# A change to a kernel

A Trainium2 kernel in raw Bass. Each change is traced through the code before it is run; then its result is given, and at the end why.

## The inputs

From the reference program:

~~~python
kernel_name = 'mk_adj_preln_d1_adj_256_747664'
_drawn_inputs = setup_inputs
def setup_inputs(seed: int = 0):
    np.random.seed(seed)
    _w = jnp.asarray
    def _rec_inputs():
        import jax
        import jax.numpy as jnp
        _gk = jax.random.key(seed)
        x = -0.0005207 + 1.001 * jax.random.normal(jax.random.fold_in(_gk, 1), (8192, 256), jnp.float32)
        _a = jax.random.bernoulli(jax.random.fold_in(_gk, 2), 0.00195312, (8192, 8192))
        _a = jnp.logical_or(_a, jnp.swapaxes(_a, -1, -2))
        _a = jnp.logical_or(_a, jnp.eye(8192, dtype=bool))
        adj = _a.astype(jnp.int32)
        return x, adj
    x, adj = _rec_inputs()
    def _L0_gnn_setup():
        import jax, jax.numpy as jnp
        import numpy as np
        N, D, H = (8192, 256, 128)
        NEG_BIG = -1000000000.0
        LEAKY_SLOPE = 0.01
        key = jax.random.key(seed)
        ks = jax.random.split(key, 6)
        inlayer = jax.random.normal(ks[0], (N, D), jnp.float32)
        inlayer2 = jax.random.normal(ks[1], (N, D), jnp.float32)
        adj_mat = jax.random.randint(ks[2], (N, N), 0, 2, jnp.int32)
        W = jax.random.uniform(ks[3], (H, D), jnp.float32, -1.0, 1.0) * np.float32(np.sqrt(6.0 / (D + H)))
        b = jnp.zeros((H,), jnp.float32)
        w1 = jax.random.uniform(ks[4], (H,), jnp.float32, -1.0, 1.0) * np.float32(np.sqrt(6.0 / (H + 1)))
        b1 = jnp.zeros((1,), jnp.float32)
        w2 = jax.random.uniform(ks[5], (H,), jnp.float32, -1.0, 1.0) * np.float32(np.sqrt(6.0 / (H + 1)))
        b2 = jnp.zeros((1,), jnp.float32)
        return {'inlayer': inlayer, 'inlayer2': inlayer2, 'adj_mat': adj_mat, 'W': W, 'b': b, 'w1': w1, 'b1': b1, 'w2': w2, 'b2': b2}
    _L0_gnn_all = _L0_gnn_setup()
    _L0_gnn_in = {k: v for k, v in _L0_gnn_all.items() if k in ('inlayer2', 'W', 'b', 'w1', 'b1', 'w2', 'b2', )}
    del _L0_gnn_all
    return {
        "x": x,
        "adj": adj,
        "L0_gnn_inlayer2": _L0_gnn_in["inlayer2"],
        "L0_gnn_W": _L0_gnn_in["W"],
        "L0_gnn_b": _L0_gnn_in["b"],
        "L0_gnn_w1": _L0_gnn_in["w1"],
        "L0_gnn_b1": _L0_gnn_in["b1"],
        "L0_gnn_w2": _L0_gnn_in["w2"],
        "L0_gnn_b2": _L0_gnn_in["b2"],
    }
def setup_inputs(seed=0):
    import zlib
    import numpy as np
    out = dict(_drawn_inputs(seed))
    spreads = {'L0_gnn_b': (0.0, 0.657)}
    factors = {}
    for name, (base, spread) in spreads.items():
        noise = np.random.default_rng([zlib.crc32(name.encode()), seed]).standard_normal(out[name].shape)
        drawn = base * np.exp(spread * noise) if base else spread * noise
        out[name] = jnp.asarray(drawn.astype(out[name].dtype))
    for name, factor in factors.items():
        out[name] = (out[name] * factor).astype(out[name].dtype)
    return out
~~~

## The kernel

This version passes the check below. Parts that the changes do not touch are left out, as marked.

~~~python
from contextlib import ExitStack
import concourse.bass as bass
from concourse import mybir
ALU = mybir.AluOpType
ACT = mybir.ActivationFunctionType
AX = mybir.AxisListType
F32 = mybir.dt.float32
F16 = mybir.dt.float16
BF16 = mybir.dt.bfloat16
I32 = mybir.dt.int32
P = 128
B = 32
Q = P // B
SLOPE = 0.01
EPS = 1e-5
H_SCALE = 2.0 ** 11
W_SCALE = 2.0 ** 15
M_SCALE = 2.0 ** 17
def graph_attention(nc, x, adj, inlayer2, W, b, w1, b1, w2, b2, out):
    N, D = x.shape
    HID = W.shape[0]
    ROWS = N // P
    CHUNK = 4096
    NCH = N // CHUNK
    CQ = CHUNK // Q
    MC = CQ // B
    TS = 8
    NS = ROWS // TS
    SC = MC // TS
    SQ = TS * B
    DV = D + 1
    DVP = D + 32
# ... lines 33 to 36 left out
    AS = 2
# ... lines 38 to 43 left out
    with ExitStack() as ctx:
        def sb(name, shape, dt):
            return ctx.enter_context(nc.sbuf_tensor(name, shape, dt))
        def sem(name):
            return ctx.enter_context(nc.semaphore(name))
        H = sb("H", [P, ROWS, 2, DVP], F16)
        b_word = sb("b_word", [P, NCH * CQ], F32)
# ... lines 51 to 54 left out
        wgt = sb("wgt", [P, NCH, Q, CQ], F32)
        wT = sb("wT", [P, 4, TS, P], F32)
# ... lines 57 to 66 left out
        same = sb("same", [P, B], F32)
        w12 = sb("w12", [P, 2], F32)
        b_col = sb("b_col", [P, 1], F32)
        b12 = sb("b12", [1, 2], F32)
# ... lines 71 to 78 stand in the diff
        low = sb("low", [P, ROWS], F32)
        var_eps = sb("var_eps", [P, ROWS], F32)
        neg_mul = sb("neg_mul", [P, ROWS], F32)
        D_neg = sb("D_neg", [P, ROWS], F32)
        x_sum = sb("x_sum", [P, AS * TS], F32)
        neg_mean = sb("neg_mean", [P, AS * TS], F32)
        square_sum = sb("square_sum", [P, AS * TS], F32)
        minus_half = sb("minus_half", [P, TS], F32)
        rstd = sb("rstd", [P, ROWS], F32)
        D_big = sb("D_big", [P, ROWS], F32)
        D_inv = sb("D_inv", [P, ROWS], F32)
        D_parts = sb("D_parts", [P, ROWS, 2], F16)
# ... lines 91 to 97 stand in the diff
        row0_mask = [[rp[:, 0, :], rp[:, 1, :], acc_room, rp[:, 0, :]], [rp[:, 1, :], rp[:, 0, :], rp[:, 1, :], rp[:, 0, :]]]
        small = ctx.enter_context(nc.psum_tensor("small", [P, 2, 512], F32))
        t_ps = small[:, 0, :]
        hm_ps = small[:, 0, 0:D]
        cst_ps = small[:, 0, 0:2]
# ... lines 103 to 109 stand in the diff
            return words.bitcast(F16).rearrange("p (n e) -> p n e", e=2)[:, :, 0]
        wT_words = wT[:, :, :, :].rearrange("p a t i -> p (a t i)")
        w_hi = upper_half(wT_words).rearrange("p (a t i) -> p a t i", a=4, t=TS)
        w_lo = lower_half(wT_words).rearrange("p (a t i) -> p a t i", a=4, t=TS)
# ... lines 114 to 123 left out
        def in2_stage(k):
            slot = wgt[:, k // 2, :, :].rearrange("p g n -> p (g n)") if k < 4 else \
                adj_sb[:, (k - 4) // 2, :].bitcast(F32)
            return slot[:, (k % 2) * TS * D:(k % 2 + 1) * TS * D].rearrange("p (t d) -> p t d", d=D)
        def x_stage(k):
            strip_room = H[:, TS * k:TS * (k + 1), :, :].rearrange("p t a d -> p (t a d)").bitcast(F32)
            return strip_room[:, RAW:RAW + TS * D].rearrange("p (t d) -> p t d", d=D)
# ... lines 131 to 134 left out
        V = h_f32[:, 1, :, :].rearrange("p t d -> p (t d)").rearrange(
# ... lines 136 to 138 left out
        f_cols = wgt[:, 1, 0:2, :].rearrange("p g n -> p (g n)")
        b_f32 = wgt[:, 1, 2:4, :].rearrange("p g n -> p (g n)")
        w_loaded = sem("w_loaded")
        biases_loaded = sem("biases_loaded")
# ... lines 143 to 148 stand in the diff
        b_rep_ready = sem("b_rep_ready")
        pick_ready = sem("pick_ready")
# ... lines 151 to 153 left out
        u_ready = sem("u_ready")
# ... lines 155 to 165 left out
        b_ps_ready = sem("b_ps_ready")
        b_ready = sem("b_ready")
# ... lines 168 to 178 stand in the diff
        neg_mean_ready = sem("neg_mean_ready")
        square_var_ready = sem("square_var_ready")
        var_ready = sem("var_ready")
# ... lines 182 to 184 left out
        hi_ready = sem("hi_ready")
        lo_ready = sem("lo_ready")
        hi_act_ready = sem("hi_act_ready")
        lo_dve_ready = sem("lo_dve_ready")
        D_column_ready = sem("D_column_ready")
        h_sum_done = sem("h_sum_done")
        h_sum_ready = sem("h_sum_ready")
        h_mean_ps_ready = sem("h_mean_ps_ready")
        adj_loaded = [sem(f"adj_loaded{c}") for c in range(NCH)]
        m_ready = sem("m_ready")
        p_ready = sem("p_ready")
        t_ready = sem("t_ready")
        mm_done = sem("mm_done")
        x_loaded = [sem(f"x_loaded{i}") for i in range(2)]
        fin_step = sem("fin_step")
        scaled = sem("scaled")
# ... lines 201 to 204 left out
        def row_tiles(eng, body, ahead=0):
            body(0, 0, 0)
            for v in range(ahead):
                body(2 * v + 1, 1, v)
                body(2 * v + 2, 0, v + 1)
            with eng.Fori(ahead, ROWS // 2 - 1) as v:
                body(2 * v + 1, 1, v)
                body(2 * v + 2, 0, v + 1)
# ... lines 213 to 218 stand in the diff
                eng.dma_start(stage[B * q:B * (q + 1), :, :], source[k // SC, k % SC, q]).then_inc(signal, 16)
        def load_adj(eng, I, c, quadrants=(0, 2, 1, 3)):
            for q in quadrants:
                eng.dma_start(adj_sb[B * q:B * (q + 1), c, :].rearrange("r (g n) -> r g n", g=Q),
                              adj_q[I, c, q]).then_inc(adj_loaded[c], 16)
        def load_in2(eng, first, end, quadrants):
            for k in range(first, end):
                load_strip(eng, in2_stage(k), in2_q, k, in2_loaded[k], quadrants)
        def load_x(eng, first, end, quadrants):
            for k in range(first, end):
                load_strip(eng, x_stage(k), x_q, k, xs_loaded[k], quadrants)
# ... lines 230 to 239 stand in the diff
        @block.sync
        def _(sp):
            sp.dma_start(W_sb[:, :], W).then_inc(w_loaded, 16)
# ... lines 243 to 248 stand in the diff
            for i in range(2):
                sp.dma_start(x_res[:, i, :], x_rows[i]).then_inc(x_loaded[i], 16)
# ... lines 251 to 257 stand in the diff
                        sp.dma_start(out_rows[I - 2], o_sb[:, par, :]).then_inc(o_stored[par], 16)
                        sp.dma_start(x_res[:, par, :], x_rows[I]).then_inc(x_loaded[par], 16)
            row_tiles(sp, body, ahead=1)
            for i in range(2):
                sp.wait_ge(o_ready, ROWS - 1 + i)
                sp.dma_start(out_rows[ROWS - 2 + i], o_sb[:, i, :]).then_inc(o_stored[i], 16)
            for i in range(2):
                sp.wait_ge(o_stored[i], 16 * ROWS // 2)
        @block.gpsimd
        def _(pool):
            nc.gpsimd.memset(ident[:, :], 0.0).then_inc(zeroed, 1)
            nc.gpsimd.memset(minus_half[:, :], -0.5).then_inc(zeroed, 1)
# ... lines 270 to 280 stand in the diff
                else:
                    pool.wait_ge(var_ready, k - AS + 1)
                nc.gpsimd.tensor_tensor(rstd[:, at], var_eps[:, at], minus_half[:, :], ALU.pow).then_inc(rstd_ready, 1)
            def scale_D():
                pool.wait_ge(D_exp, 1)
# ... lines 286 to 289 left out
            def affine(k):
                at = slice(TS * k, TS * (k + 1))
                pool.wait_ge(rstd_ready, rstd_order.index(k) + 1)
                nc.gpsimd.tensor_tensor(h_mul[:, at], rstd[:, at], D_big[:, at], ALU.mult).then_inc(h_mul_ready, 1)
                if k < AS:
                    pool.wait_ge(neg_mean_ready, k + 1)
                    pool.wait_ge(h_mul_ready, k + 1)
                    nc.gpsimd.tensor_tensor(h_add[:, at], neg_mean[:, at], h_mul[:, at],
                                            ALU.mult).then_inc(h_affine_ready, 1)
                else:
# ... lines 300 to 307 stand in the diff
                nc.gpsimd.tensor_copy(H[:, TS * k:TS * (k + 1), :, D],
# ... lines 309 to 315 stand in the diff
                pool.wait_ge(o_stored[par], 16 * half)
                pool.wait_ge(scaled, I + 1)
                pool.wait_ge(x_loaded[par], 16 * half + 16)
                nc.gpsimd.tensor_tensor(x_res[:, par, :], o_raw[:, par, :], x_res[:, par, :],
                                        ALU.add).then_inc(pool_step, 1)
                nc.gpsimd.tensor_scalar(o_sb[:, par, :], h_mean[:, :], no_nb[:, par:par + 1], None,
                                        ALU.mult).then_inc(pool_step, 1)
# ... lines 323 to 343 stand in the diff
        def _(act):
            act.dma_start(b_col[:, :], b.rearrange("(h o) -> h o", o=1)).then_inc(biases_loaded, 16)
            act.dma_start(b12[:, 0:1], b1.rearrange("(h o) -> h o", o=1)).then_inc(biases_loaded, 16)
            act.dma_start(b12[:, 1:2], b2.rearrange("(h o) -> h o", o=1)).then_inc(biases_loaded, 16)
            first_loads(act, (2, 3))
            def f_to_sbuf(c):
# ... lines 350 to 365 stand in the diff
                                     scale=M_SCALE).then_inc(m_ready, 1)
            def scale_rows(I, par, half):
                act.wait_ge(fin_step, 3 * I + 3)
                if not is_row(I, 0):
                    act.wait_ge(o_ready, I - 1)
                nc.scalar.activation(o_raw[:, par, :], acc[:, par, 0:D], ACT.Copy,
                                     scale=r_den[:, par:par + 1]).then_inc(scaled, 1)
            def values(n):
                act.wait_ge(h_affine_ready, n // 2 + 1)
                if n == HR - 1:
# ... lines 376 to 382 stand in the diff
                    nc.scalar.activation(h_slot(n)[:, t, :], x_stage(n // 2)[:, j % TS, :], ACT.Relu,
                                         scale=h_mul[:, j:j + 1], bias=h_add[:, j:j + 1]).then_inc(h_ready, 1)
            def high_of_values(n):
                act.wait_ge(h_ready, HALF * (n + 1))
                nc.scalar.copy(H[:, HALF * n:HALF * (n + 1), 0, 0:D], h_slot(n)).then_inc(hi_act_ready, 1)
            def x_pass(n, k, func, accum, **kw):
                if n >= HALF:
                    act.wait_ge(x_passes, n - HALF + 1)
                t = n % TS
                nc.scalar.activation(o_room[:, n % HALF, :], x_stage(k)[:, t, :], func,
                                     accum_out=accum[:, TS * k + t:TS * k + t + 1], **kw).then_inc(x_passes, 1)
# ... lines 394 to 472 stand in the diff
                scale_rows(ROWS - 2 + i, i, ROWS // 2 - 1)
        @block.vector
        def _(dve):
            steps = [0]
            def then_wait(ins):
                steps[0] += 1
                ins.then_inc(dve_step, 1)
                dve.wait_ge(dve_step, steps[0])
# ... lines 481 to 500 left out
            for a in range(Q):
                nc.vector.tensor_scalar(V[:, :, B * a:B * (a + 1)].rearrange("p m (o v) -> p m o v", o=2),
# ... lines 503 to 508 stand in the diff
            turn_in2(1)
# ... lines 510 to 518 left out
            def chunk_f(c):
                at = slice(c * ROWS // NCH, (c + 1) * ROWS // NCH)
                dve.wait_ge(f_rows_ready, c + 1)
                dve.wait_ge(in2T_ready, 2 * SC)
                then_wait(nc.vector.transpose(f_cols[:, c * CQ:(c + 1) * CQ], f_rows[:, c * CQ:(c + 1) * CQ]))
                then_wait(nc.vector.tensor_copy(f_col[:, at, :], f_cols[:, c * CQ:(c + 1) * CQ].rearrange(
                    "p (j o v) -> p j o v", o=2, v=B // 2)[:, :, :, 0]))
# ... lines 526 to 575 stand in the diff
                then_wait(nc.vector.tensor_scalar(upper_half(words), upper_half(values), W_SCALE, None, ALU.mult))
# ... lines 577 to 599 stand in the diff
                                        ALU.is_equal).then_inc(fin_step, 1)
            def finish_1(I, par, half):
                dve.wait_ge(fin_step, 3 * I + 1)
                nc.vector.tensor_tensor(den[:, par:par + 1], acc[:, par, D:DV], no_nb[:, par:par + 1],
                                        ALU.add).then_inc(fin_step, 1)
# ... lines 605 to 667 stand in the diff
                def next_weights(g, c):
                    if c == 0:
                        weights(I, g, 1)
                    elif not is_row(I, ROWS - 1):
                        weights(I + 1, g, 0)
                for u in range(NS):
                    c, g = divmod(u, Q)
                    if g == 0:
# ... lines 676 to 680 left out
                        if u == 4:
                            finish_previous(finish_2)
                    else:
                        next_weights(g, c)
# ... lines 685 to 695 stand in the diff
            for step in (finish_0, finish_1, finish_2):
                step(ROWS - 1, 1, ROWS // 2 - 1)
        @block.tensor
        def _(pe):
            pe.wait_ge(w_loaded, 3 * 16)
            pe.wait_ge(w_rep_ready, 1)
            for m in range(FM):
                mm = pe.matmul(U_ps[:, 2 * m:2 * (m + 1)], W_rep[:, m, :, :], w12[:, :],
# ... lines 704 to 709 left out
            def f_of_strip(k):
                pe.wait_ge(in2T_ready, 2 * (k + 1))
                for m in range(FM):
                    mm = pe.matmul(rp[:, k // SC, SQ * (k % SC):SQ * (k % SC + 1)], V[:, m, :], in2T[:, k % 2, m, :],
                                   start=(m == 0), stop=(m == FM - 1))
                mm.then_inc(f_done, 1)
            def b_exponents(c):
                pe.wait_ge(f_rows_ready, c + 1)
                for n in range(2):
                    mm = pe.matmul(rp[:, c, n * 512:(n + 1) * 512], f2_of[:, :],
                                   f_rows[:, c * CQ + n * 512:c * CQ + (n + 1) * 512], start=True, stop=True)
                mm.then_inc(b_ps_ready, 1)
            pe.wait_ge(u_ready, Q)
# ... lines 723 to 773 stand in the diff
    import concourse.bacc as bacc
# ... lines 775 to 785 left out
~~~

## The check

Each version is built for the chip and then run in the instruction-level simulator with its race detector on. The run must end, and the outputs must be finite and agree with the reference within bounds. A version can fail by a data race, a semaphore race, a deadlock, NaN or inf, wrong values, a read of memory that it has not written, or a refusal by the build. The simulator fills memory that was never written with NaN and refuses most reads of bytes that still belong to an earlier tile.

## Change 1, to the kernel above

~~~diff
--- before.py
+++ after.py
@@ -71,8 +71,7 @@
         ones = sb("ones", [P, P], F32)
         cst = sb("cst", [P, 2], F32)
         f_col = sb("f_col", [P, ROWS, 2], F32)
-        stats = sb("stats", [P, ROWS, 6], F32)
-        mv = sb("mv", [P, ROWS, 2], F32)
+        stats = sb("stats", [P, ROWS, 3], F32)
         tiny = sb("tiny", [P, 8], F32)
         f2_rel = sb("f2_rel", [P, ROWS], F32)
         t_row = sb("t_row", [P, ROWS], F32)
@@ -91,7 +90,7 @@
         D_inv_parts = sb("D_inv_parts", [P, ROWS, 2], F16)
         h_mul = sb("h_mul", [P, ROWS], F32)
         h_add = sb("h_add", [P, ROWS], F32)
-        h_sum = sb("h_sum", [2, D], F32)
+        h_sum = sb("h_sum", [P, D], F32)
         rp = ctx.enter_context(nc.psum_tensor("rp", [P, 2, CQ], F32))
         acc = ctx.enter_context(nc.psum_tensor("acc", [P, 2, 512], F32))
         acc_room = acc[:, :, :].rearrange("p a n -> p (a n)")
@@ -103,7 +102,7 @@
         U_ps = small[:, 1, 0:2 * FM]
         fm_ps = small[0:1, 1, 256:256 + P]
         F_ps = small[:, 1, 384:385]
-        hs_ps = small[0:2, 1, 0:D]
+        hs_ps = small[:, 1, 0:D]
         def upper_half(words):
             return words.bitcast(BF16).rearrange("p (n e) -> p n e", e=2)[:, :, 1]
         def lower_half(words):
@@ -143,6 +142,7 @@
         in2_loaded = [sem(f"in2_loaded{i}") for i in range(NS)]
         xs_loaded = [sem(f"xs_loaded{i}") for i in range(NS)]
         zeroed = sem("zeroed")
+        hs_zeroed = sem("hs_zeroed")
         ident_ready = sem("ident_ready")
         quads_ready = sem("quads_ready")
         ones_ready = sem("ones_ready")
@@ -168,11 +168,11 @@
         low_ready = sem("low_ready")
         t_ps_ready = sem("t_ps_ready")
         c_exp = sem("c_exp")
-        packed = sem("packed")
         D_exp = sem("D_exp")
         D_scaled = sem("D_scaled")
         h_mul_ready = sem("h_mul_ready")
         neg_mul_ready = sem("neg_mul_ready")
+        D_high_ready = sem("D_high_ready")
         D_parts_ready = sem("D_parts_ready")
         stats_ready = sem("stats_ready")
         x_passes = sem("x_passes")
@@ -213,6 +213,25 @@
             body(ROWS - 1, 1, ROWS // 2 - 1)
         def is_row(I, n):
             return type(I) is int and I == n
+        two_rows = ((0, 0, 0), (0, 1, 0), (0, 2, 0), (0, 3, 0), (0, 0, 1), (0, 1, 1), (1, 0, 0), (1, 1, 0),
+                    (1, 2, 0), (1, 3, 0), (0, 2, 1), (0, 3, 1), (1, 0, 1), (1, 1, 1), (1, 2, 1), (1, 3, 1))
+        strip_order = ((0, 0), (0, 1), (0, 2), (0, 3), (1, 0), (1, 1), (1, 2), (0, 4),
+                       (1, 3), (0, 5), (1, 4), (1, 5), (0, 6), (0, 7), (1, 6), (1, 7))
+        def first_two(I):
+            return is_row(I, 0) or is_row(I, 1)
+        def nth_part(I, g, c):
+            return two_rows.index((I, g, c)) + 1 if first_two(I) else 8 * I + (Q * c + g + 1)
+        def nth_strip(I, k):
+            return strip_order.index((I, k)) + 1 if first_two(I) else 8 * I + (k + 1)
+        def wgt_slot(I, c):
+            return I if first_two(I) else c
+        def wT_slot(I, k):
+            return (nth_strip(I, k) - 1) % 4 if first_two(I) else k % 4
+        def wait_high(eng, n):
+            if n % 4 == 0:
+                eng.wait_ge(hi_ready, n // 4 + 1)
+            else:
+                eng.wait_ge(hi_act_ready, n - n // 4)
         block = ctx.enter_context(nc.Block())
         def load_strip(eng, stage, source, k, signal, quadrants):
             for q in quadrants:
@@ -230,10 +249,7 @@
         def first_loads(eng, quadrants):
             load_in2(eng, 0, 4, quadrants)
             load_x(eng, 0, 1, quadrants)
-            load_in2(eng, 4, 6, quadrants)
-            load_x(eng, 1, 2, quadrants)
-            load_in2(eng, 6, 8, quadrants)
-            load_x(eng, 2, 4, quadrants)
+            load_in2(eng, 4, 8, quadrants)
         def first_adj(eng, c, quadrants):
             eng.wait_ge(in2T_ready, 2 * (6 + 2 * c))
             load_adj(eng, 0, c, quadrants)
@@ -243,6 +259,7 @@
             sp.dma_start(w12[:, 0:1], w1.rearrange("(h o) -> h o", o=1)).then_inc(w_loaded, 16)
             sp.dma_start(w12[:, 1:2], w2.rearrange("(h o) -> h o", o=1)).then_inc(w_loaded, 16)
             first_loads(sp, (0, 1))
+            load_x(sp, 1, 4, (0, 1))
             first_adj(sp, 0, (0, 1))
             load_x(sp, 4, 8, (0, 1))
             first_adj(sp, 1, (0, 1))
@@ -251,7 +268,7 @@
             def body(I, par, half):
                 for n in range(NS):
                     if n % Q == Q - 1 and not is_row(I, ROWS - 1):
-                        sp.wait_ge(m_ready, 8 * I + (n + 1))
+                        sp.wait_ge(m_ready, nth_part(I, Q - 1, n // Q))
                         load_adj(sp, I + 1, n // Q)
                     if n == NS - 1 and not (is_row(I, 0) or is_row(I, 1)):
                         sp.wait_ge(o_ready, I - 1)
@@ -270,11 +287,11 @@
             pool.wait_ge(zeroed, 2)
             nc.gpsimd.affine_select(out=ident[:, :], in_=ident[:, :], compare_op=ALU.not_equal, fill=1.0, base=0,
                                     pattern=[[-1, P]], channel_multiplier=1).then_inc(ident_ready, 1)
-            rstd_order = (0, 2, 3, 1, 4, 5, 6, 7)
+            rstd_order = (0, 2, 1, 3, 4, 5, 6, 7)
             def rstds(k):
                 at = slice(TS * k, TS * (k + 1))
                 if k < AS:
-                    pool.wait_ge(x_passes, TS * (AS + k + 1))
+                    pool.wait_ge(x_passes, 2 * TS * (k + 1))
                     nc.gpsimd.tensor_scalar(var_eps[:, at], square_sum[:, at], 1.0 / D, EPS, ALU.mult,
                                             ALU.add).then_inc(square_var_ready, 1)
                     pool.wait_ge(square_var_ready, k + 1)
@@ -300,8 +317,18 @@
                     nc.gpsimd.tensor_tensor(neg_mul[:, at], rstd[:, at], D_neg[:, at], ALU.mult).then_inc(neg_mul_ready, 1)
                     pool.wait_ge(neg_mul_ready, k - AS + 1)
                     pool.wait_ge(h_mul_ready, k + 1)
-                    nc.gpsimd.tensor_tensor(h_add[:, at], mv[:, at, 0], neg_mul[:, at],
+                    nc.gpsimd.tensor_tensor(h_add[:, at], stats[:, at, 1], neg_mul[:, at],
                                             ALU.mult).then_inc(h_affine_ready, 1)
+            def parts_of_D():
+                pool.wait_ge(D_exp, 2)
+                nc.gpsimd.tensor_copy(D_parts[:, :, 0], D_big[:, :]).then_inc(D_high_ready, 1)
+                nc.gpsimd.tensor_copy(D_inv_parts[:, :, 0], D_inv[:, :]).then_inc(D_high_ready, 1)
+                pool.wait_ge(D_high_ready, 1)
+                nc.gpsimd.tensor_tensor(D_parts[:, :, 1], D_big[:, :], D_parts[:, :, 0],
+                                        ALU.subtract).then_inc(D_parts_ready, 1)
+                pool.wait_ge(D_high_ready, 2)
+                nc.gpsimd.tensor_tensor(D_inv_parts[:, :, 1], D_inv[:, :], D_inv_parts[:, :, 0],
+                                        ALU.subtract).then_inc(D_parts_ready, 1)
             def D_column(k):
                 pool.wait_ge(h_ready, TS * (k + 1))
                 pool.wait_ge(D_parts_ready, 1)
@@ -309,7 +336,7 @@
                                       D_parts[:, TS * k:TS * (k + 1), :]).then_inc(D_column_ready, 1)
             def low_of_values(n):
                 pool.wait_ge(h_ready, HALF * (n + 1))
-                pool.wait_ge(hi_ready, n // 2 + 1)
+                wait_high(pool, n)
                 nc.gpsimd.tensor_tensor(H[:, HALF * n:HALF * (n + 1), 1, 0:D], h_slot(n),
                                         H[:, HALF * n:HALF * (n + 1), 0, 0:D], ALU.subtract).then_inc(lo_ready, 1)
             def finish(I, par, half):
@@ -323,21 +350,40 @@
                 pool.wait_ge(pool_step, 2 * I + 2)
                 nc.gpsimd.tensor_tensor(o_sb[:, par, :], o_sb[:, par, :], x_res[:, par, :],
                                         ALU.add).then_inc(o_ready, 1)
-            for k in (0, 2, 3, 1):
-                rstds(k)
+            rstds(0)
+            rstds(2)
+            rstds(1)
             scale_D()
-            for k in range(4):
-                affine(k)
+            affine(0)
+            affine(1)
+            parts_of_D()
             low_of_values(0)
+            D_column(0)
+            rstds(3)
+            affine(2)
             rstds(4)
+            D_column(1)
+            affine(3)
+            low_of_values(2)
             affine(4)
-            D_column(0)
-            for k in range(1, NS):
-                low_of_values(2 * k)
-                if k + 4 < NS:
-                    rstds(k + 4)
-                    affine(k + 4)
-                D_column(k)
+            rstds(5)
+            D_column(2)
+            low_of_values(4)
+            affine(5)
+            low_of_values(6)
+            D_column(3)
+            rstds(6)
+            rstds(7)
+            D_column(4)
+            low_of_values(8)
+            affine(6)
+            D_column(5)
+            low_of_values(10)
+            affine(7)
+            D_column(6)
+            low_of_values(12)
+            D_column(7)
+            low_of_values(14)
             pool.wait_ge(h_mean_done, 1)
             row_tiles(pool, finish, ahead=1)
         @block.scalar
@@ -350,16 +396,21 @@
                 act.wait_ge(f_done, SC * (c + 1))
                 nc.scalar.copy(f_rows[:, c * CQ:(c + 1) * CQ], rp[:, c, :]).then_inc(f_rows_ready, 1)
             def b_of_chunk(c):
-                act.wait_ge(b_ps_ready, c + 1)
+                act.wait_ge(b_ps_ready, 2 - c)
                 nc.scalar.activation(b_f32[:, c * CQ:(c + 1) * CQ], rp[:, c, :], ACT.Exp, scale=1.0 - SLOPE,
                                      bias=tiny[:, 3:4]).then_inc(b_ready, 1)
             def mask_part(I, g, c):
-                if not is_row(I, 0):
-                    act.wait_ge(p_ready, 8 * I + (Q * c + g - 7))
-                if is_row(I, 0) and c == 0 and g < 2:
-                    act.wait_ge(b_ready, g + 1)
-                if is_row(I, 0) and Q * c + g >= 3:
-                    act.wait_ge(p_ready, (1, 2, 4, 5, 6)[Q * c + g - 3])
+                n = Q * c + g
+                if is_row(I, 0) and n < 2:
+                    act.wait_ge(b_ready, 2 - g)
+                if is_row(I, 0) and n >= 3:
+                    act.wait_ge(p_ready, nth_part(0, *((0, 0), (1, 0), (3, 0), (0, 1), (1, 1))[n - 3]))
+                if is_row(I, 1):
+                    act.wait_ge(p_ready, 1)
+                if is_row(I, 2):
+                    act.wait_ge(p_ready, nth_part(1, g, c))
+                if not (first_two(I) or is_row(I, 2)):
+                    act.wait_ge(p_ready, 8 * I + (n - 7))
                 act.wait_ge(adj_loaded[c], 16 * Q * (I + 1))
                 place = row0_mask[c][g] if is_row(I, 0) else mask[:, c, g * CQ:(g + 1) * CQ]
                 nc.scalar.activation(place, adj_sb[:, c, g * CQ:(g + 1) * CQ], ACT.Relu,
@@ -376,7 +427,7 @@
                     act.wait_ge(x_passes, 2 * TS * AS)
                 if n >= HR:
                     m = n - HR
-                    act.wait_ge(hi_act_ready if m % 2 else hi_ready, m // 2 + 1)
+                    wait_high(act, m)
                     act.wait_ge(lo_dve_ready if m % 2 else lo_ready, m // 2 + 1)
                 for t in range(HALF):
                     j = HALF * n + t
@@ -394,79 +445,96 @@
             def sums(k):
                 act.wait_ge(xs_loaded[k], 64)
                 for t in range(TS):
-                    x_pass(TS * k + t, k, ACT.Copy, x_sum)
-                act.wait_ge(x_passes, TS * (k + 1))
+                    x_pass(2 * TS * k + t, k, ACT.Copy, x_sum)
+                act.wait_ge(x_passes, 2 * TS * k + TS)
                 nc.scalar.mul(neg_mean[:, TS * k:TS * (k + 1)], x_sum[:, TS * k:TS * (k + 1)],
                               -1.0 / D).then_inc(neg_mean_ready, 1)
             def squares(k):
                 act.wait_ge(neg_mean_ready, k + 1)
                 for t in range(TS):
-                    x_pass(TS * (AS + k) + t, k, ACT.Square, square_sum, bias=neg_mean[:, TS * k + t:TS * k + t + 1])
+                    x_pass(2 * TS * k + TS + t, k, ACT.Square, square_sum, bias=neg_mean[:, TS * k + t:TS * k + t + 1])
             sums(0)
-            sums(1)
+            load_x(act, 1, 2, (2, 3))
+            squares(0)
+            load_x(act, 2, 3, (2, 3))
+            load_x(act, 3, 4, (2, 3))
             f_to_sbuf(0)
             first_adj(act, 0, (2, 3))
             load_x(act, 4, 5, (2, 3))
-            squares(0)
+            sums(1)
             f_to_sbuf(1)
+            squares(1)
             load_x(act, 5, 6, (2, 3))
-            squares(1)
-            load_x(act, 6, 8, (2, 3))
             act.wait_ge(f2_rel_ready, 1)
             nc.scalar.activation(D_big[:, :], f2_rel[:, :], ACT.Exp, scale=SLOPE).then_inc(D_exp, 1)
             nc.scalar.activation(D_inv[:, :], f2_rel[:, :], ACT.Exp, scale=-SLOPE).then_inc(D_exp, 1)
             act.wait_ge(f_offset_ready, 1)
+            b_of_chunk(1)
             b_of_chunk(0)
-            b_of_chunk(1)
-            first_adj(act, 1, (2, 3))
+            values(0)
             act.wait_ge(t_ps_ready, 1)
             nc.scalar.activation(c_f32[:, :].rearrange("p (c q m) -> p q c m", c=NCH, q=Q),
                                  t_ps[:, 0:Q * ROWS].rearrange("p (q c m) -> p q c m", q=Q, c=NCH),
                                  ACT.Exp).then_inc(c_exp, 1)
-            values(0)
             mask_part(0, 0, 0)
+            mask_part(0, 1, 0)
+            load_x(act, 6, 7, (2, 3))
+            mask_part(0, 2, 0)
             values(1)
-            mask_part(0, 1, 0)
+            mask_part(0, 3, 0)
+            values(2)
+            values(3)
+            load_x(act, 7, 8, (2, 3))
             high_of_values(1)
-            mask_part(0, 2, 0)
-            values(2)
-            mask_part(0, 3, 0)
+            high_of_values(2)
+            first_adj(act, 1, (2, 3))
+            values(4)
+            values(5)
+            high_of_values(3)
+            high_of_values(5)
+            values(6)
             mask_part(0, 0, 1)
-            values(3)
-            values(4)
-            high_of_values(3)
             mask_part(0, 1, 1)
-            values(5)
-            values(6)
-            high_of_values(5)
+            high_of_values(6)
             values(7)
+            mask_part(1, 0, 0)
+            high_of_values(7)
+            mask_part(1, 1, 0)
+            mask_part(1, 2, 0)
+            mask_part(1, 3, 0)
+            mask_part(0, 2, 1)
+            mask_part(0, 3, 1)
             values(8)
-            high_of_values(7)
             values(9)
-            mask_part(0, 2, 1)
+            values(10)
             high_of_values(9)
-            mask_part(0, 3, 1)
-            values(10)
             values(11)
+            high_of_values(10)
+            mask_part(1, 0, 1)
+            high_of_values(11)
+            mask_part(1, 1, 1)
+            mask_part(1, 2, 1)
             values(12)
-            high_of_values(11)
+            mask_part(1, 3, 1)
             values(13)
-            mask_part(1, 0, 0)
             high_of_values(13)
             values(14)
             values(15)
-            mask_part(1, 1, 0)
+            high_of_values(14)
+            mask_part(2, 0, 0)
             high_of_values(15)
-            mask_part(1, 2, 0)
-            mask_part(1, 3, 0)
-            act.wait_ge(packed, 1)
-            for g in range(Q):
-                mask_part(1, g, 1)
+            mask_part(2, 1, 0)
+            mask_part(2, 2, 0)
+            mask_part(2, 3, 0)
+            scale_rows(0, 0, 0)
             def body(I, par, half):
-                if not (is_row(I, 0) or is_row(I, 1)):
-                    for c in range(NCH):
-                        for g in range(Q):
+                if first_two(I):
+                    return
+                for c in range(NCH):
+                    for g in range(Q):
+                        if not (is_row(I, 2) and c == 0):
                             mask_part(I, g, c)
+                if not is_row(I, 2):
                     scale_rows(I - 2, par, half - 1)
             row_tiles(act, body, ahead=1)
             for i in range(2):
@@ -503,6 +571,8 @@
                                         U_ps.rearrange("p (m o) -> p m o", m=FM).unsqueeze(3)
                                         .broadcast_to([P, FM, 2, B // 2]),
                                         quads[:, B * a:B * a + 1], None, ALU.mult).then_inc(u_ready, 1)
+            dve.wait_ge(u_ready, Q)
+            nc.vector.memset(hs_ps, 0.0).then_inc(hs_zeroed, 1)
             dve.wait_ge(cst_ps_ready, 1)
             nc.vector.tensor_copy(cst[:, :], cst_ps).then_inc(u_ready, 1)
             dve.wait_ge(ident_ready, 1)
@@ -526,50 +596,48 @@
                 then_wait(nc.vector.reduce_max(tiny[:, 6 + c:7 + c], f_col[:, at, 1], AX.X))
                 if c == 1:
                     nc.vector.tensor_tensor(tiny[:, 0:1], tiny[:, 6:7], tiny[:, 7:8], ALU.max).then_inc(f_max_part, 1)
+            pair_stats = stats[:, :, :].rearrange("p (j e) s -> p j (e s)", e=2)
             def raw_stats(first, end):
-                for j in range(first, end):
+                for j in range(first, end, 2):
                     if j == first or j % TS == 0:
                         dve.wait_ge(xs_loaded[j // TS], 64)
-                    nc.vector.bn_stats(out=stats[:, j, :], in_=x_stage(j // TS)[:, j % TS, :]).then_inc(stats_ready, 1)
-            def mean_var(k):
+                    nc.vector.bn_stats(out=pair_stats[:, j // 2, :],
+                                       in_=x_stage(j // TS)[:, j % TS:j % TS + 2, :].rearrange("p t d -> p d t")
+                                       ).then_inc(stats_ready, 1)
+            def variance(k):
                 at = slice(TS * k, TS * (k + 1))
-                dve.wait_ge(stats_ready, TS * (k - AS + 1))
-                for j in range(TS * k, TS * (k + 1)):
-                    ins = nc.vector.bn_aggr(out=mv[:, j, :], in_=stats[:, j, :])
-                then_wait(ins)
-                nc.vector.tensor_scalar(var_eps[:, at], mv[:, at, 1], EPS, None, ALU.add).then_inc(var_ready, 1)
+                dve.wait_ge(stats_ready, TS // 2 * (k - AS + 1))
+                nc.vector.tensor_scalar(var_eps[:, at], stats[:, at, 2], 1.0 / D, EPS, ALU.mult,
+                                        ALU.add).then_inc(var_ready, 1)
             for k in range(2, NS):
                 turn_in2(k)
-            raw_stats(16, 28)
-            mean_var(2)
             chunk_f(0)
-            raw_stats(28, 31)
+            raw_stats(16, 20)
+            raw_stats(20, 24)
             chunk_f(1)
-            raw_stats(31, 32)
-            mean_var(3)
+            variance(2)
             dve.wait_ge(u_ready, Q + 1)
             then_wait(nc.vector.tensor_tensor(tiny[:, 4:5], cst[:, 0:1], cst[:, 1:2], ALU.add))
             dve.wait_ge(fm_ps_ready, 1)
             nc.vector.reduce_max(tiny[0:1, 1:2], fm_ps, AX.X).then_inc(f_max_ready, 1)
-            raw_stats(32, 34)
+            raw_stats(24, 28)
             dve.wait_ge(F_ps_ready, 1)
             then_wait(nc.vector.tensor_copy(tiny[:, 2:3], F_ps))
             nc.vector.tensor_scalar(f2_rel[:, :], f_col[:, :, 1], tiny[:, 2:3], None,
                                     ALU.subtract).then_inc(f2_rel_ready, 1)
             nc.vector.tensor_scalar(tiny[:, 3:4], F_ps, SLOPE - 1.0, None, ALU.mult).then_inc(f_offset_ready, 1)
+            raw_stats(28, 32)
             then_wait(nc.vector.tensor_tensor(tiny[:, 5:6], tiny[:, 4:5], tiny[:, 2:3], ALU.add))
             then_wait(nc.vector.tensor_scalar(t_row[:, :], f_col[:, :, 0], tiny[:, 5:6], 1.0 - SLOPE, ALU.add, ALU.mult))
             nc.vector.tensor_scalar(low[:, :], t_row[:, :], -1.0, 0.0, ALU.mult, ALU.min).then_inc(low_ready, 1)
-            raw_stats(34, 40)
-            mean_var(4)
-            raw_stats(40, 44)
+            variance(3)
             def high_of_values(n):
                 dve.wait_ge(h_ready, HALF * (n + 1))
                 nc.vector.tensor_copy(H[:, HALF * n:HALF * (n + 1), 0, 0:D], h_slot(n)).then_inc(hi_ready, 1)
             def low_of_values(n):
                 at = slice(HALF * n, HALF * (n + 1))
                 dve.wait_ge(h_ready, HALF * (n + 1))
-                dve.wait_ge(hi_act_ready, n // 2 + 1)
+                wait_high(dve, n)
                 nc.vector.tensor_tensor(H[:, at, 1, 0:D], h_slot(n), H[:, at, 0, 0:D],
                                         ALU.subtract).then_inc(lo_dve_ready, 1)
             def pack(words, values):
@@ -577,23 +645,27 @@
                 return nc.vector.scalar_tensor_tensor(out=lower_half(words), in0=values, scalar=W_SCALE,
                                                       in1=upper_half(words), op0=ALU.mult, op1=ALU.subtract)
             def pack_b(c):
-                dve.wait_ge(b_ready, c + 1)
+                dve.wait_ge(b_ready, 2 - c)
                 return pack(b_word[:, c * CQ:(c + 1) * CQ], b_f32[:, c * CQ:(c + 1) * CQ])
             def weights(I, g, c):
-                dve.wait_ge(m_ready, 8 * I + (Q * c + g + 1))
+                dve.wait_ge(m_ready, nth_part(I, g, c))
+                if first_two(I) and c == 1 and g == 0:
+                    dve.wait_ge(t_ready, nth_strip(I, 3))
+                if is_row(I, 2) and c == 0 and g == 0:
+                    dve.wait_ge(t_ready, nth_strip(0, 7))
                 shown = row0_mask[c][g] if is_row(I, 0) else mask[:, c, g * CQ:(g + 1) * CQ]
-                nc.vector.scalar_tensor_tensor(out=wgt[:, c, g, :], in0=b_word[:, c * CQ:(c + 1) * CQ],
+                nc.vector.scalar_tensor_tensor(out=wgt[:, wgt_slot(I, c), g, :], in0=b_word[:, c * CQ:(c + 1) * CQ],
                                                scalar=c_word[:, bass.ds(Q * I + g, 1)],
                                                in1=shown, op0=ALU.max, op1=ALU.min).then_inc(p_ready, 1)
             def turn(I, k):
                 c, s = divmod(k, SC)
-                dve.wait_ge(p_ready, 8 * I + Q * (c + 1))
-                if not (is_row(I, 0) and k < 4):
-                    dve.wait_ge(mm_done, 8 * I + (k - 3) if k >= 3 else 8 * I - (3 - k))
-                nc.vector.transpose(wT[:, k % 4, :, :].rearrange("p t (g r) -> p g t r", g=Q),
-                                    wgt[:, c, :, s * SQ:(s + 1) * SQ]).then_inc(t_ready, 1)
+                dve.wait_ge(p_ready, nth_part(I, Q - 1, c))
+                if not (first_two(I) and nth_strip(I, k) <= 4):
+                    dve.wait_ge(mm_done, nth_strip(I, k) - 4)
+                nc.vector.transpose(wT[:, wT_slot(I, k), :, :].rearrange("p t (g r) -> p g t r", g=Q),
+                                    wgt[:, wgt_slot(I, c), :, s * SQ:(s + 1) * SQ]).then_inc(t_ready, 1)
             def finish_0(I, par, half):
-                dve.wait_ge(mm_done, 8 * I + 8)
+                dve.wait_ge(mm_done, nth_strip(I, NS - 1))
                 if not is_row(I, 0):
                     dve.wait_ge(o_ready, I - 1)
                 nc.vector.tensor_scalar(no_nb[:, par:par + 1], acc[:, par, D:DV], 0.0, None,
@@ -605,63 +677,77 @@
             def finish_2(I, par, half):
                 dve.wait_ge(fin_step, 3 * I + 2)
                 nc.vector.reciprocal(r_den[:, par:par + 1], den[:, par:par + 1]).then_inc(fin_step, 1)
+            then_wait(pack_b(1))
             then_wait(pack_b(0))
+            high_of_values(0)
             dve.wait_ge(c_exp, 1)
             then_wait(pack(c_word[:, :], c_f32[:, :]))
-            pack_b(1).then_inc(packed, 1)
-            high_of_values(0)
+            raw_stats(32, 36)
             weights(0, 0, 0)
+            raw_stats(36, 40)
+            raw_stats(40, 44)
+            weights(0, 1, 0)
+            variance(4)
             raw_stats(44, 48)
-            mean_var(5)
-            weights(0, 1, 0)
             weights(0, 2, 0)
-            high_of_values(2)
-            dve.wait_ge(D_scaled, 2)
-            then_wait(nc.vector.tensor_copy(D_parts[:, :, 0], D_big[:, :]))
-            then_wait(nc.vector.tensor_copy(D_inv_parts[:, :, 0], D_inv[:, :]))
-            nc.vector.tensor_tensor(D_parts[:, :, 1], D_big[:, :], D_parts[:, :, 0], ALU.subtract).then_inc(D_parts_ready, 1)
-            nc.vector.tensor_tensor(D_inv_parts[:, :, 1], D_inv[:, :], D_inv_parts[:, :, 0],
-                                    ALU.subtract).then_inc(D_parts_ready, 1)
+            weights(0, 3, 0)
             low_of_values(1)
-            weights(0, 3, 0)
+            turn(0, 0)
             raw_stats(48, 52)
-            turn(0, 0)
-            weights(0, 0, 1)
+            turn(0, 1)
+            variance(5)
+            turn(0, 2)
+            raw_stats(52, 56)
             high_of_values(4)
             low_of_values(3)
-            raw_stats(52, 56)
-            mean_var(6)
+            low_of_values(5)
+            turn(0, 3)
             raw_stats(56, 60)
-            turn(0, 1)
-            high_of_values(6)
-            low_of_values(5)
+            weights(0, 0, 1)
+            weights(0, 1, 1)
             raw_stats(60, 64)
-            mean_var(7)
-            turn(0, 2)
-            weights(0, 1, 1)
-            high_of_values(8)
+            weights(1, 0, 0)
             low_of_values(7)
-            turn(0, 3)
-            weights(0, 2, 1)
-            low_of_values(9)
-            high_of_values(10)
-            weights(0, 3, 1)
-            turn(0, 4)
-            high_of_values(12)
-            low_of_values(11)
-            turn(0, 5)
-            turn(0, 6)
-            low_of_values(13)
-            high_of_values(14)
-            dve.wait_ge(t_ready, 4)
-            weights(1, 0, 0)
-            turn(0, 7)
-            low_of_values(15)
+            variance(6)
             weights(1, 1, 0)
             weights(1, 2, 0)
             weights(1, 3, 0)
+            turn(1, 0)
+            variance(7)
+            turn(1, 1)
+            turn(1, 2)
+            high_of_values(8)
+            weights(0, 2, 1)
+            weights(0, 3, 1)
+            low_of_values(9)
+            turn(0, 4)
+            turn(1, 3)
+            turn(0, 5)
+            weights(1, 0, 1)
+            low_of_values(11)
+            weights(1, 1, 1)
+            weights(1, 2, 1)
+            weights(1, 3, 1)
+            turn(1, 4)
+            high_of_values(12)
+            turn(1, 5)
+            turn(0, 6)
+            low_of_values(13)
+            turn(0, 7)
+            turn(1, 6)
+            low_of_values(15)
+            weights(2, 0, 0)
+            weights(2, 1, 0)
+            weights(2, 2, 0)
+            weights(2, 3, 0)
+            turn(1, 7)
+            finish_0(0, 0, 0)
+            finish_1(0, 0, 0)
+            finish_2(0, 0, 0)
+            dve.wait_ge(h_sum_done, 1)
+            nc.vector.tensor_scalar(h_sum[:, :], hs_ps, 1.0 / (H_SCALE * N), None, ALU.mult).then_inc(h_sum_ready, 1)
             def body(I, par, half):
-                if is_row(I, 0):
+                if first_two(I):
                     return
                 def finish_previous(step):
                     step(I - 1, 1 - par, half - 1 + par)
@@ -685,11 +771,7 @@
                         turn(I, u)
                         if u == 3:
                             finish_previous(finish_0)
-                    if is_row(I, 1) and u == 1:
-                        dve.wait_ge(h_sum_done, 1)
-                        nc.vector.tensor_scalar(h_sum[:, :], hs_ps, 1.0 / (H_SCALE * N), None,
-                                                ALU.mult).then_inc(h_sum_ready, 1)
-                    if is_row(I, 1) and u == 2:
+                    if is_row(I, 2) and u == 2:
                         dve.wait_ge(h_mean_ps_ready, 1)
                         nc.vector.tensor_copy(h_mean[:, :], hm_ps).then_inc(h_mean_done, 1)
             row_tiles(dve, body, ahead=1)
@@ -723,51 +805,62 @@
             for k in range(NS):
                 f_of_strip(k)
             pe.wait_ge(f2_of_ready, 1)
-            b_exponents(0)
+            b_exponents(1)
             pe.wait_ge(ident_ready, 1)
             pe.wait_ge(f_max_part, 1)
             pe.wait_ge(u_ready, Q + 1)
             pe.transpose(fm_ps, tiny[:, 0:1], ident[:, :]).then_inc(fm_ps_ready, 1)
             pe.wait_ge(f_max_ready, 1)
             pe.matmul(F_ps, ones[0:1, :], tiny[0:1, 1:2], start=True, stop=True).then_inc(F_ps_ready, 1)
-            b_exponents(1)
+            b_exponents(0)
             pe.wait_ge(low_ready, 1)
             pe.wait_ge(pick_ready, Q + 1)
             for q in range(Q):
                 mm = pe.matmul(t_ps[:, ROWS * q:ROWS * (q + 1)], pick[:, q, :], low[:, :], start=True, stop=True)
             mm.then_inc(t_ps_ready, 1)
             def products(I, par, k):
-                pe.wait_ge(t_ready, 8 * I + (k + 1))
+                pe.wait_ge(t_ready, nth_strip(I, k))
+                if is_row(I, 0):
+                    pe.wait_ge(hi_ready, k // 2 + 1)
+                    pe.wait_ge(hi_act_ready, 2 * (k + 1) - (k // 2 + 1))
+                    for part in (lo_ready, lo_dve_ready, D_column_ready):
+                        pe.wait_ge(part, k + 1)
+                slot = wT_slot(I, k)
                 for t in range(TS):
                     j = TS * k + t
                     for part in range(2):
-                        pe.matmul(acc[:, par, 0:DV], w_hi[:, k % 4, t, :], H[:, j, part, 0:DV],
+                        pe.matmul(acc[:, par, 0:DV], w_hi[:, slot, t, :], H[:, j, part, 0:DV],
                                   start=(j == 0 and part == 0), stop=False)
-                    mm = pe.matmul(acc[:, par, 0:DV], w_lo[:, k % 4, t, :], H[:, j, 0, 0:DV],
+                    mm = pe.matmul(acc[:, par, 0:DV], w_lo[:, slot, t, :], H[:, j, 0, 0:DV],
                                    start=False, stop=(j == ROWS - 1))
                 mm.then_inc(mm_done, 1)
             def sum_of_values(k):
-                pe.wait_ge(D_parts_ready, 2)
-                for j in range(TS * k, TS * (k + 1)):
-                    for part in range(2):
-                        mm = pe.matmul(hs_ps, D_inv_parts[:, j, :], H[:, j, part, 0:D],
-                                       start=(j == 0 and part == 0), stop=(j == ROWS - 1 and part == 1))
+                if k == 0:
+                    pe.wait_ge(D_parts_ready, 2)
+                    pe.wait_ge(hs_zeroed, 1)
+                for part in range(2):
+                    for j in range(TS * k, TS * (k + 1)):
+                        a = B * (j % Q)
+                        mm = pe.matmul(hs_ps[a:a + 2, :], D_inv_parts[:, j, :], H[:, j, part, 0:D],
+                                       start=(j < Q and part == 0), stop=(j >= ROWS - Q and part == 1))
                 return mm
+            for I, k in strip_order:
+                products(I, I, k)
+                if I == 0:
+                    mm = sum_of_values(k)
+                    if k == NS - 1:
+                        mm.then_inc(h_sum_done, 1)
+            pe.wait_ge(h_sum_ready, 1)
+            pe.matmul(hm_ps, ones[:, :], h_sum[:, :], start=True, stop=True).then_inc(h_mean_ps_ready, 1)
+            pe.wait_ge(scaled, 1)
             def body(I, par, half):
+                if first_two(I):
+                    return
                 for k in range(NS):
                     if k == NS - 1:
                         pe.wait_ge(scaled, I)
-                    if is_row(I, 0):
-                        for part in (hi_ready, hi_act_ready, lo_ready, lo_dve_ready, D_column_ready):
-                            pe.wait_ge(part, k + 1)
                     products(I, par, k)
-                    if is_row(I, 0):
-                        mm = sum_of_values(k)
-                if is_row(I, 0):
-                    mm.then_inc(h_sum_done, 1)
-                    pe.wait_ge(h_sum_ready, 1)
-                    pe.matmul(hm_ps, ones[0:2, :], h_sum[:, :], start=True, stop=True).then_inc(h_mean_ps_ready, 1)
-            row_tiles(pe, body)
+            row_tiles(pe, body, ahead=1)
 _INS = ["x", "adj", "L0_gnn_inlayer2", "L0_gnn_W", "L0_gnn_b", "L0_gnn_w1", "L0_gnn_b1", "L0_gnn_w2", "L0_gnn_b2"]
 def kernel(**inputs):
     import numpy as np
~~~

### Trace

1. Hunks in diff order.
 - `stats` becomes [P, ROWS, 3] and `mv` goes. `h_sum` becomes [P, D]; `hs_ps` becomes all partitions of `small` bank 1, columns 0:256.
 - Semaphores: `hs_zeroed` and `D_high_ready` come, `packed` goes.
 - New tables `two_rows`, `strip_order`, and helpers `nth_part`, `nth_strip`, `wgt_slot`, `wT_slot`, `wait_high`.
 - x loads are reordered over SP and ACT; SP's adj waits use `nth_part`.
 - Pool: new `rstd_order`, `parts_of_D`, new schedule. ACT: chunk order 1,0, mask waits, `x_pass` numbering, new schedule with `scale_rows(0,0,0)`.
 - DVE: `hs_ps` memset, paired `bn_stats`, `variance`, rows 0 and 1 interleaved, row-2 weights and row-0 finish ahead of the loop.
 - PE: `b_exponents` reversed, interleaved products, quadrant sums, K=128 mean matmul, `ahead=1`.

2. Table against issue order. ACT masks run (0,0..3,c0), (0,0..1,c1), (1,0..3,c0), (0,2..3,c1), (1,0..3,c1): exactly `two_rows`, 1 to 16. DVE weights have the same order. Turns run 0.0-0.3, 1.0, 1.1, 1.2, 0.4, 1.3, 0.5, 1.4, 1.5, 0.6, 0.7, 1.6, 1.7, equal to `strip_order`. Row 2 starts at 17 in both formulas, so counts join.

3. Is a row-0 mask place overwritten early? n=3 (rp0) waits p 1; n=4 (rp1) p 2; n=5 (rp0) p 4; n=6 (rp1) p 5; n=7 (rp0) p 6. Each is the previous user of that half. n=0 waits b_ready 2 (chunk 0 now second), n=1 waits 1. n=2 uses `acc_room`; PE writes acc only after t_ready 1, which follows p 4. No two engines meet in a bank there.

4. Later masks. Row 1 waits p 1. That also replaces `packed`: `then_wait(pack_b(1))`, `then_wait(pack_b(0))` and `then_wait(pack(c_word...))` all precede `weights(0,0,0)`. Row 2 waits `nth_part(1,g,c)`; row 3 n=0 waits 17, which is (2,0,0). The buffers under `mask` and `c_f32` are left out, but the packing reads are finished by p 1.

5. `wgt` slots. Slot 0 holds row 0: c=1 overwrites after t_ready 4 = strip (0,3). Slot 1: `weights(1,0,0)` to `weights(1,3,0)` cover `f_cols` and `b_f32`, whose readers ended with waits. `weights(1,0,1)` waits t_ready 9 = (1,3). `weights(2,0,0)` waits 14 = (0,7). Row 2 c=1 goes to slot 1 after turn(1,7) on the same engine; the loop's own wait is in left-out lines. `wT`: strip n uses (n-1)%4 and waits mm_done n-4; n=5 waits 1; row 2 k=0 is n=17, slot 0, wait 13. Consistent.

6. High halves. DVE does 0,4,8,12; `hi_ready` n//4+1 fits. ACT does 1,2,3,5,6,7,9,10,11,13,14,15; n-n//4 gives 1..12 in that order. PE k=0 waits hi 1, act 1; k=3 hi 2, act 6; k=7 hi 4, act 12. `lo_ready`, `lo_dve_ready` and `D_column_ready` each rise in strip order. Every (1,k) follows (0,k) on PE, which covers row 1's lack of H waits.

7. `x_pass`: sums(0) 0-7, squares(0) 8-15, sums(1) 16-23, squares(1) 24-31. Pool waits 16 and 32; the mean waits 8 and 24. These fit.

8. Statistics. `bn_stats` gets [P, 256, 2] read as alternating rows, 512 elements, and six outputs: two triples for even and odd elements. With that output layout each triple is one row's count, mean and squared-deviation sum, so `stats[:, at, 1]` is the mean and entry 2 times 1/D the variance. The Trainium skill does not state the triple. The removed code fed the same six numbers to `bn_aggr`, and count-scaled variance is the reading under which 1/D is right. `stats_ready` rises 4 per strip: strip 2 waits 4, strip 7 waits 24. This stays a moderate risk.

9. `parts_of_D` waits D_exp 2, whereas the removed DVE code waited D_scaled 2. Could it copy an unscaled `D_big`? `scale_D` is earlier on the same Pool queue and its body is left out. All operands are elementwise on identical partitions, so each Q7 core keeps its own partitions. `affine(0)` and `affine(1)`, which also read `D_big`, run between with completion waits. Nothing printed shows a failure. The second subtraction waits D_high 2, the first 1; `D_column` waits parts 1, PE waits 2.

10. PSUM sum. The memset waits `u_ready` Q, so `U_ps` has been read. fm's transpose waits Q+1, on the copy after the memset, and `f_max_part`, much later; it lies at columns 256 up. PE waits `hs_zeroed`. Output `hs_ps[a:a+2]`, a = 0,32,64,96, is a legal column tile. Start is j=0..3 part 0, one per quadrant. The Trainium skill's PSUM page says `first_mm` clears bits over bank and written quadrants only, so the four groups do not disturb one another. Stop is j=60..63 part 1, each quadrant's last. The other 120 partitions keep memset zeros, so `ones[:, :]` over 128 rows sums eight live rows, high and low parts together. Full initialization of `ones` is in left-out lines; its shape was already [P, P].

11. Hang test, with HR taken as 4 since its line is left out. values(0) needs affine(0): x passes, D_exp and variance(2), all earlier. Pool low(0) needs DVE high 0, before any mask dependency. values(4) needs lo 1; values(6) needs low 2, after affine(3), fed by variance(4). values(8) needs lo 3 = low(4), after rstds(5), variance(5). values(12) needs low(8), whose high 8 follows turn(1,2), mm_done 3, strip (0,2): ready. values(15) needs low 11, after weights(1,0,1), whose mask precedes values(12). turn(0,7) waits mm 10 = (0,5), needing D column 6 with h_ready 48: ready. HR = 3 shifts the waits by one slot, and the values on which they rest are still issued earlier.

12. Loads: xs 6 and 7 are issued on ACT before masks and values that depend on nothing later; DVE reads them at rows 48 and 56. SP waits m 4, 12, then 10, 16: no cycle. An adj load for the next row is issued only after the preceding load's full count was consumed.

13. H against `x_stage`: high and low of half n write after h_ready 4(n+1). An x strip is 8192 of 9216 bytes; with its offset at the end of the room, row 4 starts at byte 5120, beyond the first half's 4608. `RAW` is left out, but this condition is unchanged by the diff.

14. Finishing. finish_0(0) waits mm_done 14; scale waits fin_step 3; PE waits scaled 1 before row 2 reuses acc bank 0, and scaled 2 at row 2's k=7 before row 3. ACT does scale 1 after row 3's masks, whose p waits end at 24 = (2,3,1), which DVE issues early in row 2. Pool's `h_mean_done` comes at row 2 u=2, after PE's mean matmul. It closes.

15. Weighing: no fault found. The riskiest new access is the full read of `hs_ps`, closed by `nc.vector.memset(hs_ps, 0.0).then_inc(hs_zeroed, 1)` and PE's wait. Remaining doubt lies in the paired `bn_stats` form and hidden aliases. The forecast is a pass.

Verdict before the run: it passes the check (chance of passing: 79 in 100).

### Result

The version passed the check. It also gave the right result on a Trainium2 chip.

## Why change 1 passed

A near version failed with a data race:

~~~text
RaceCondition: Single-core race (core 0)
READ(wT) without proper synchronization with prior op WRITE(wT) which is DVE instruction #140, but this READ is only synchronized with DVE instructions through #139.
Prior Instruction I-1244 : DVE StreamTranspose wait:S[mm_done]>=13 out=[dt.float32@wT_set:[[4096, 128], [32, 4], [128, 8], [1, 32]]] in=[dt.float32@wgt_set:[[8192, 128], [1024, 4], [1, 256]]]  update:S[t_ready]++1
[cut]
~~~

From that version to this one:

~~~diff
--- before.py
+++ after.py
@@ -861,5 +861,5 @@
                         pe.wait_ge(scaled, I)
                     products(I, par, k)
-            row_tiles(pe, body)
+            row_tiles(pe, body, ahead=1)
 _INS = ["x", "adj", "L0_gnn_inlayer2", "L0_gnn_W", "L0_gnn_b", "L0_gnn_w1", "L0_gnn_b1", "L0_gnn_w2", "L0_gnn_b2"]
 def kernel(**inputs):
~~~

The place most easily broken is the handover from interleaved rows 0 and 1 to the loop. PE computes both rows under `for I, k in strip_order`, so its row body must skip them: `if first_two(I): return`. `is_row` tests `type(I) is int`, so the skip works only where `row_tiles` passes Python integers. `row_tiles(pe, body, ahead=1)` issues rows 0, 1 and 2 that way and starts `Fori` at row 3.

In the near version `ahead` is 0: ahead of `Fori` only row 0 is issued as an integer, and `Fori` starts at row 1. There `first_two(I)` is false, so row 1 is multiplied again. Its `nth_strip` takes the formula `8 * I + (k + 1)`; for k=0 that is 9, reached long before, and `wT_slot` gives slot 0.

The message's write waits for mm_done 13. In `turn`, 13 is `nth_strip - 4` for strip 17, row 2, k=0, also slot 0. The PE read is synchronized only through DVE #139, the writer is #140. The reader is likely the repeated row 1, k=0, since its instruction is not printed. With `ahead=1`, row 2, k=0 waits t_ready 17, which covers that write.

The deciding rule comes from the code: the skip and the special counts exist only for integer rows. The race itself comes from the message.

The trace in hindsight. The forecast was right, but the trace never tested the deciding point: step 1 only lists `ahead=1`, and step 2 says "so counts join" without asking whether PE's `Fori` skips row 1.

Step 12 is false in "issued on ACT before masks and values": `load_x(act, 6, 7, (2, 3))` follows `values(0)` and two masks, and `load_x(act, 7, 8, (2, 3))` follows `values(3)`. No cycle results. Step 11 is inexact in "after affine(3), fed by variance(4)": `affine(3)` uses the result of `rstds(3)`, which comes from `variance(3)`; `variance(4)` matters only because `rstds(4)` stands ahead of `affine(3)` in the Pool queue. The recounted semaphore values hold.

The pass settles the doubts on the paired `bn_stats` layout and the aliases in the simulator; the chip run gave right results too. Step 11 guessed HR, and steps 4, 5, 9, 10 and 13 rested partly on left-out lines.

To carry over. When some rows are peeled out of a loop and skipped by a Python `type(I) is int` test, check on each engine that the loop helper passes every peeled row as an integer, or the row runs again with counts already met.
